# A change to a kernel

A Trainium2 kernel in Tile for eight cores. Each change is traced through the code before it is run; then its result is given, and at the end why.

## The inputs

From the reference program:

~~~python
kernel_name = 'mk_adaln_d2_jaxref_r4_4881b5'
~~~

The reference program's inputs, by name, type and shape, before any split over the cores:

~~~text
L0_attn_query: bfloat16 [4, 1024, 256]
L0_attn_Wq: bfloat16 [256, 256]
L0_attn_bq: bfloat16 [256]
L0_attn_Wk: bfloat16 [256, 256]
L0_attn_bk: bfloat16 [256]
L0_attn_Wv: bfloat16 [256, 256]
L0_attn_bv: bfloat16 [256]
L0_attn_Wo: bfloat16 [256, 256]
L0_attn_bo: bfloat16 [256]
L0_attn_conv_w: bfloat16 [16, 16, 3]
L0_attn_conv_b: bfloat16 [16]
L0_ffn_W_fc: bfloat16 [1024, 256]
L0_ffn_W_proj: bfloat16 [256, 1024]
L0_c: bfloat16 [4, 256]
L0_wmod: bfloat16 [256, 1536]
L1_attn_Wq: bfloat16 [256, 256]
L1_attn_bq: bfloat16 [256]
L1_attn_Wk: bfloat16 [256, 256]
L1_attn_bk: bfloat16 [256]
L1_attn_Wv: bfloat16 [256, 256]
L1_attn_bv: bfloat16 [256]
L1_attn_Wu: bfloat16 [256, 256]
L1_attn_bu: bfloat16 [256]
L1_attn_Wo: bfloat16 [256, 256]
L1_attn_bo: bfloat16 [256]
L1_attn_scale: bfloat16 [256]
L1_ffn_Wg: bfloat16 [256, 8]
L1_ffn_W1: bfloat16 [8, 256, 512]
L1_ffn_W2: bfloat16 [8, 256, 512]
L1_ffn_W3: bfloat16 [8, 512, 256]
L1_c: bfloat16 [4, 256]
L1_wmod: bfloat16 [256, 1536]
~~~

## The kernel

This version passes the check below. Parts that the changes do not touch are left out, as marked.

~~~python
import numpy as np
from concourse import mybir
import concourse.bass as bass
from concourse.masks import make_identity
F32 = mybir.dt.float32
F16 = mybir.dt.float16
BF = mybir.dt.bfloat16
FR = mybir.dt.float32r
A = mybir.ActivationFunctionType
O = mybir.AluOpType
AX = mybir.AxisListType.X
THETA = None
# ... lines 13 to 19 left out
def _thresholds():
    th = []
    for j in range(1, 6):
        lo, hi = 0.0, 4.0
        for _ in range(80):
            mid = 0.5 * (lo + hi)
            if _spike_count(mid) >= j:
                hi = mid
            else:
                lo = mid
        th.append(lo)
    return th
def input_shard_spec():
    b = ("core_a", "core_b")
    return {
# ... lines 35 to 42 stand in the diff
    nc = tc.nc
    out = outs[0]
    pe, act, dve, pool, sp = nc.tensor, nc.scalar, nc.vector, nc.gpsimd, nc.sync
    pid = nc.partition_id()
    hf = pid % 2
    table = np.zeros((8, 4), np.float32)
    for r in range(8):
        table[r] = [r % 2, 1 - r % 2, -(1 - r % 2), 0]
    flag_dram = nc.inline_tensor(table, name="flag_table")
    with (
        tc.sbuf_pool(name="const", bufs=1) as cp,
        tc.sbuf_pool(name="main", bufs=1) as mp,
        tc.sbuf_pool(name="work", bufs=2) as wp,
    ):
        _body(tc, nc, ins, outs[0], pid, hf, flag_dram, cp, mp, wp)
def _body(tc, nc, ins, out, pid, hf, flag_dram, cp, mp, wp):
    pe, act, dve, pool, sp = nc.tensor, nc.scalar, nc.vector, nc.gpsimd, nc.sync
    x_in = ins["L0_attn_query"]
    orecv = cp.tile([128, 8, 512], BF, name="orecv")
    srecv = cp.tile([128, 8, 256], BF, name="srecv")
    yrecv = [cp.tile([128, 8, 512], BF, name="yrecv%d" % i) for i in range(2)]
    kcm = tc.sbuf_pool(name="attk", bufs=1)
    kp = kcm.__enter__()
    scm = tc.sbuf_pool(name="stage0", bufs=1)
    s0 = scm.__enter__()
    xt = mp.tile([128, 8, 256], BF, name="xt")
    sp.dma_start(out=xt[:, 0:4, :], in_=x_in[0, bass.ds(hf * 512, 512), :].rearrange("(j p) e -> p j e", p=128))
    sp.dma_start(out=xt[:, 4:8, :], in_=x_in[0, bass.ds(512 - hf * 512, 512), :].rearrange("(j p) e -> p j e", p=128))
    def load(name, shape, src, eng=sp, dtype=BF, pool_=cp):
        t = pool_.tile(shape, dtype, name=name)
        eng.dma_start(out=t[:], in_=src)
        return t
    def stash(dst, src, eng=sp):
        eng.dma_start(out=dst, in_=src)
# ... lines 77 to 105 stand in the diff
    bvu1 = cp.tile([1, 512], BF, name="bvu1")
    sp.dma_start(out=bvu1[:, 0:256], in_=ins["L1_attn_bv"][:].rearrange("(a p) -> a p", a=1))
    sp.dma_start(out=bvu1[:, 256:512], in_=ins["L1_attn_bu"][:].rearrange("(a p) -> a p", a=1))
    bo1 = load("bo1", [1, 256], ins["L1_attn_bo"][:].rearrange("(a p) -> a p", a=1))
# ... lines 110 to 135 stand in the diff
    bmask = cp.tile([128, 4, 32], F32, name="bmask")
    pool.memset(bmask[:], 1.0)
    pool.affine_select(out=bmask[:], in_=bmask[:], pattern=[[-32, 4], [0, 32]], compare_op=O.is_ge, fill=0.0, base=0, channel_multiplier=1)
    pool.affine_select(out=bmask[:], in_=bmask[:], pattern=[[32, 4], [0, 32]], compare_op=O.is_ge, fill=0.0, base=31, channel_multiplier=-1)
    def rstd_of(var_ap, n, tag):
        v = wp.tile([128, 8], F32, name="rv_" + tag, tag="rv")
        r = wp.tile([128, 8], F32, name="rr_" + tag, tag="rr", bufs=4)
        pool.tensor_scalar(v[:, :n], var_ap, 1e-5, 1.0, op0=O.add, op1=O.mult)
        pool.tensor_tensor(r[:, :n], v[:, :n], phalf[:, :n], op=O.pow)
        return r
    def stats(src, mv):
# ... lines 147 to 354 stand in the diff
            for m in range(2):
                for n in range(2):
# ... lines 357 to 363 stand in the diff
            for kb in range(8):
                pe.transpose(ps[:, kb * 128 : kb * 128 + 128], P[i][:, kb * 128 : kb * 128 + 128], id16[:])
            PT[i] = ap.tile([128, 1024], F16, name="PT", tag="PT")
            if i % 2:
                dve.tensor_copy(PT[i][:], ps[:])
            else:
                act.activation(PT[i][:], ps[:], A.Copy)
# ... lines 371 to 401 stand in the diff
    x2 = mp.tile([128, 4, 256], F32, name="x2")
    x3 = mp.tile([128, 4, 256], F32, name="x3")
    theta = _thresholds()
    def norm_T(pp, x, cols, ci, dst, tag):
        for j in range(4):
            m_ = wp.tile([128, 2], F32, name="mv" + tag, tag="mvn", bufs=4)
            stats(x[:, j, :], m_[:])
            r = rstd_of(m_[:, 1:2], 1, tag + str(j))
            xn_ = wp.tile([128, 256], F16, name="xn" + tag, tag="xnn", bufs=4)
            dve.tensor_scalar(xn_[:], x[:, j, :], m_[:, 0:1], r[:, 0:1], op0=O.subtract, op1=O.mult)
            pt = pp.tile([128, 2, 128], F16, name="ptn" + tag, tag="ptn")
            for k in range(2):
                pe.transpose(pt[:, k, :], xn_[:, k * 128 : k * 128 + 128], id16[:])
            for k in range(2):
                act.activation(dst[:, k, j * 128 : j * 128 + 128], pt[:, k, :], A.Identity, scale=cols[:, ci + 2 + k : ci + 3 + k], bias=cols[:, ci + k : ci + k + 1])
    with tc.psum_pool(name="ps2", bufs=2) as pp:
        orot = mp.tile([128, 512], F16, name="orot")
        peer = orecv[:].rearrange("p (b h) f -> p b h f", h=2)
        dve.tensor_copy(orot[:].bitcast(BF), peer[:, bass.ds(pid // 2, 1), bass.ds(1 - hf, 1), :].rearrange("p a b f -> p (a b f)"))
        OT = mp.tile([128, 2, 512], F16, name="OT")
        for j in range(4):
# ... lines 423 to 435 stand in the diff
            for k in range(2):
                pe.matmul(ph[:], lhsT=wfcT[:, k, f * 128 : f * 128 + 128], rhs=h2[:, k, :], start=k == 0, stop=k == 1)
            rl = wp.tile([128, 512], F16, name="rl", tag="rl", bufs=3)
            act.activation(rl[:], ph[:], A.Relu)
            dve.tensor_tensor(hid[:, f, :], rl[:], rl[:], op=O.mult)
        gb5 = cp.tile([128, 256], F32, name="gb5")
        dve.tensor_scalar(gb5[:], gate0[:, 256:512], 0.2, None, op0=O.mult)
        for j in range(4):
            py = pp.tile([128, 256], F32, name="py", tag="px")
            for f in range(8):
                pe.matmul(py[:], lhsT=hid[:, f, j * 128 : j * 128 + 128], rhs=wpjT[:, f, :], start=f == 0, stop=f == 7)
            cnt = wp.tile([128, 256], BF, name="cnt", tag="cnt")
            dve.tensor_scalar(cnt[:], py[:], theta[0], None, op0=O.is_gt)
            for t in theta[1:]:
                dve.scalar_tensor_tensor(cnt[:], py[:], t, cnt[:], op0=O.is_gt, op1=O.add)
# ... lines 451 to 463 stand in the diff
        dve.tensor_copy(bqf[:, 2:4], bk1[:])
        dve.tensor_scalar(bqm[:], bqf[:], -1.0, None, op0=O.add)
        h3 = mp.tile([128, 2, 512], F16, name="h3")
        norm_T(pp, x2, cols1, 0, h3, "b")
    fcm.__exit__(None, None, None)
    l1cm = tc.sbuf_pool(name="l1", bufs=2, reuse_waits="tile")
    wp = l1cm.__enter__()
    q1 = wp.tile([128, 2, 512], F16, name="q1", bufs=1)
    k1 = wp.tile([128, 2, 512], F16, name="k1", bufs=1)
# ... lines 473 to 476 left out
        tc.psum_pool(name="psA", bufs=1) as pE,
        tc.psum_pool(name="psB", bufs=2) as pp,
        tc.psum_pool(name="psC", bufs=1) as pS,
    ):
        for i, (w, dst) in enumerate(((l1T["Wk"], k1), (l1T["Wq"], q1))):
            bi = 2 if i == 0 else 0
            for m in range(2):
                ps = pp.tile([128, 512], F32, name="pqk", tag="b")
# ... lines 485 to 491 left out
        for j in range(4):
            ps = pp.tile([128, 512], F32, name="pvu", tag="b")
# ... lines 494 to 497 left out
        for j in range(4):
            pt = pp.tile([128, 2, 128], F16, name="ptk", tag="b")
# ... lines 500 to 508 left out
        cc.remote_dma_broadcast_einops(srecv[:], St[:, 3].rearrange("p m f -> p (m f)"), remote_sem=cc.sems[1], repeat="R p f -> S p R f")
        cc.wait_inc(cc.sems[1], 16, acquire=[srecv[:]])
        Rm = wp.tile([128, 2, 128], BF, name="Rm", bufs=1)
        first = srecv[:].rearrange("p (b h) f -> p b h f", h=2)[:, :, 0, :]
# ... lines 513 to 527 left out
        for j in range(4):
# ... lines 529 to 548 left out
            pool.tensor_tensor(rm[:, 0:1], ss[:, 1:2], half[:], op=O.pow)
            dve.tensor_scalar(rm[:, 0:1], rm[:, 0:1], 1e-8, None, op0=O.add)
            dve.reciprocal(rm[:, 1:2], rm[:, 0:1])
            dve.scalar_tensor_tensor(z[:, j, :], po[:], rm[:, 1:2], vu[:, j, 256:512], op0=O.mult, op1=O.mult)
        zT = wp.tile([128, 2, 512], F16, name="zT", bufs=1)
        for j in range(4):
            pt = pp.tile([128, 2, 128], F16, name="ptz", tag="b")
            for m in range(2):
                pe.transpose(pt[:, m, :], z[:, j, m * 128 : m * 128 + 128], id16[:])
# ... lines 558 to 565 stand in the diff
    h4 = mp.tile([128, 2, 512], F16, name="h4")
    acc = mp.tile([128, 4, 256], F32, name="acc")
    with (
        tc.psum_pool(name="psH", bufs=2) as pH,
        tc.psum_pool(name="psY", bufs=2) as pY,
        tc.psum_pool(name="psG", bufs=1) as pG,
    ):
        norm_T(pG, x3, cols1, 4, h4, "c")
# ... lines 574 to 593 left out
        for e in range(8):
            g = wp.tile([128, 4, 512], F16, name="moeg", tag="moeg")
            for f in range(4):
                pa = pH.tile([128, 512], F32, name="pa", tag="pa")
                pb = pH.tile([128, 512], F32, name="pbm", tag="pb")
# ... lines 599 to 614 left out
        for g2 in range(2):
# ... lines 616 to 619 left out
            cc.remote_dma_broadcast_einops(yrecv[g2][:], ys[:, 2 * g2 : 2 * g2 + 2].rearrange("p j e -> p (j e)"), remote_sem=cc.sems[2 + g2], repeat="R p f -> S p R f")
        for g2 in range(2):
            cc.wait_inc(cc.sems[2 + g2], 16, acquire=[yrecv[g2][:]])
            dst = out[:, :, :].rearrange("b (h g j p) e -> g p (b h) j e", h=2, g=2, j=2, p=128)[g2]
            src = yrecv[g2][:].rearrange("p r (j e) -> p r j e", j=2)
# ... lines 625 to 629 left out
~~~

## The check

Each version is built for the chip and then run in the instruction-level simulator with its race detector on. The run must end, and the outputs must be finite and agree with the reference within bounds. A version can fail by a data race, a semaphore race, a deadlock, NaN or inf, wrong values, a read of memory that it has not written, or a refusal by the build. The simulator fills memory that was never written with NaN and refuses most reads of bytes that still belong to an earlier tile. Tile gives a tile its slot at its first write; tiles of one tag take their slots in the order in which the code first writes them, while other ready work may be reordered; a deadlock over slots is found when the kernel is built. The race detector takes semaphore waits and drains, with what follows from them, as order. Queue order serves between TensorE's matmuls and transposes, except in the row-tile case below; on another engine it does not order a compute instruction's write after an earlier compute instruction's read, whatever the distance. It also counts as data races, when nothing orders them, two engines on one PSUM bank and 32-partition quadrant, reads included; two matmuls from different row tiles of one tiling mode into one bank and quadrant; and two Pool instructions in which different Q7 cores both read or both write the same 16 partitions, the cores being counted from each operand's start partition. A wait on an engine's compute instruction covers its earlier compute instructions. Most reads of SBUF or PSUM bytes last written under another tensor's name are refused, padding included.

## Change 1, to the kernel above

~~~diff
--- before.py
+++ after.py
@@ -35,8 +35,6 @@
         "L0_attn_query": (b, None, None),
         "L0_c": (b, None),
         "L1_c": (b, None),
-        "L0_attn_Wv": ("hbm", None),
-        "L0_attn_bv": ("hbm",),
         "L0_attn_conv_w": ("hbm", None, None),
     }
 def kernel(tc, ins, outs):
@@ -77,29 +75,30 @@
         return dst
     def part(t, lo_, a):
         return lambda f: t[:].rearrange("p r f -> p (r f)")[:, lo_ : lo_ + a * f].rearrange("p (a f) -> p a f", a=a)
-    c0 = load("c0", [128, 2], ins["L0_c"][0].rearrange("(a p) -> p a", p=128))
-    wm0 = stash(part(orecv, 0, 2)(1536), ins["L0_wmod"][:, :].rearrange("(a p) f -> p a f", p=128))
+    c0 = load("c0", [128, 2], ins["L0_c"][0].rearrange("(a p) -> p a", p=128), act)
+    wm0a = stash(part(orecv, 0, 2)(512), ins["L0_wmod"][:, 0:512].rearrange("(a p) f -> p a f", p=128), act)
+    wk = load("wk", [128, 2, 256], ins["L0_attn_Wk"][:, :].rearrange("(a p) f -> p a f", p=128), act, pool_=s0)
     wq = load("wq", [128, 2, 256], ins["L0_attn_Wq"][:, :].rearrange("(a p) f -> p a f", p=128), act, pool_=s0)
-    wk = load("wk", [128, 2, 256], ins["L0_attn_Wk"][:, :].rearrange("(a p) f -> p a f", p=128), act, pool_=s0)
-    wv = load("wv", [128, 256], ins["L0_attn_Wv"][:, :], act, pool_=s0)
+    cw = load("cw", [16, 8, 3], ins["L0_attn_conv_w"][:, :, :].rearrange("o h t -> h o t"))
     flg = cp.tile([128, 4], F32, name="flg")
     sp.dma_start(out=flg[:], in_=flag_dram[bass.ds(pid, 1), :].broadcast_to([128, 4]))
-    cw = load("cw", [16, 8, 3], ins["L0_attn_conv_w"][:, :, :].rearrange("o h t -> h o t"))
+    bk0 = load("bk0", [128, 2], ins["L0_attn_bk"][:].rearrange("(a p) -> p a", p=128))
     bq0 = load("bq0", [128, 2], ins["L0_attn_bq"][:].rearrange("(a p) -> p a", p=128))
-    bk0 = load("bk0", [128, 2], ins["L0_attn_bk"][:].rearrange("(a p) -> p a", p=128))
-    bv0 = load("bv0", [1, 128], ins["L0_attn_bv"][:].rearrange("(a p) -> a p", a=1))
+    wv = s0.tile([128, 2, 256], BF, name="wv")
+    bv0 = cp.tile([128, 2], BF, name="bv0")
+    for i in range(2):
+        rows = bass.ds(hf * 128 if i == 0 else 128 - hf * 128, 128)
+        sp.dma_start(out=wv[:, i, :], in_=ins["L0_attn_Wv"][rows, :])
+        sp.dma_start(out=bv0[:, i : i + 1], in_=ins["L0_attn_bv"][rows].rearrange("(p a) -> p a", a=1))
+    wm0b = stash(part(orecv, 1024, 2)(1024), ins["L0_wmod"][:, 512:1536].rearrange("(a p) f -> p a f", p=128))
     bo0 = load("bo0", [1, 256], ins["L0_attn_bo"][:].rearrange("(a p) -> a p", a=1))
-    wo = s0.tile([128, 2, 256], BF, name="wo")
+    wo = cp.tile([128, 2, 256], BF, name="wo")
     wo_src = ins["L0_attn_Wo"]
     sp.dma_start(out=wo[:, :, 0:128], in_=wo_src[:, bass.ds(hf * 128, 128)].rearrange("(a p) f -> p a f", p=128))
     sp.dma_start(out=wo[:, :, 128:256], in_=wo_src[:, bass.ds(128 - hf * 128, 128)].rearrange("(a p) f -> p a f", p=128))
     wfc = stash(part(yrecv[0], 0, 8)(256), ins["L0_ffn_W_fc"][:, :].rearrange("(a p) f -> p a f", p=128))
     wpj = stash(part(yrecv[0], 2048, 2)(1024), ins["L0_ffn_W_proj"][:, :].rearrange("(a p) f -> p a f", p=128))
     c1 = load("c1", [128, 2], ins["L1_c"][0].rearrange("(a p) -> p a", p=128))
-    wm1 = stash(part(yrecv[1], 0, 2)(1536), ins["L1_wmod"][:, :].rearrange("(a p) f -> p a f", p=128))
-    l1w = {}
-    for i, n in enumerate(("Wq", "Wk", "Wv", "Wu", "Wo")):
-        l1w[n] = stash(part(srecv, 512 * i, 2)(256) if i < 4 else part(yrecv[1], 3072, 2)(256), ins["L1_attn_" + n][:, :].rearrange("(a p) f -> p a f", p=128))
     bq1 = load("bq1", [128, 2], ins["L1_attn_bq"][:].rearrange("(a p) -> p a", p=128))
     bk1 = load("bk1", [128, 2], ins["L1_attn_bk"][:].rearrange("(a p) -> p a", p=128))
     sc1 = load("sc1", [128, 2], ins["L1_attn_scale"][:].rearrange("(a p) -> p a", p=128))
@@ -110,26 +109,39 @@
     wg = load("wg", [128, 2, 8], ins["L1_ffn_Wg"][:, :].rearrange("(a p) f -> p a f", p=128))
     mw1 = cp.tile([128, 8, 2, 512], BF, name="mw1")
     mw2 = cp.tile([128, 8, 2, 512], BF, name="mw2")
-    mw3 = cp.tile([128, 8, 4, 256], BF, name="mw3")
     for h in range(2):
         e = slice(4 * h, 4 * h + 4)
         sp.dma_start(out=mw1[:, e], in_=ins["L1_ffn_W1"][e].rearrange("x (a p) f -> p x a f", p=128))
         sp.dma_start(out=mw2[:, e], in_=ins["L1_ffn_W2"][e].rearrange("x (a p) f -> p x a f", p=128))
-        sp.dma_start(out=mw3[:, e], in_=ins["L1_ffn_W3"][e].rearrange("x (a p) f -> p x a f", p=128))
+    QT = kp.tile([128, 2, 1024], FR, name="QT")
+    Kp = kp.tile([128, 2, 2, 514], F32, name="Kp")
+    V = kp.tile([128, 8, 8, 17], F16, name="V")
+    xT = s0.tile([128, 2, 1024], BF, name="xT")
+    rbc = s0.tile([128, 1024], F32, name="rbc")
+    wt = cp.tile([128, 2, 24], F32, name="wt")
+    wfcT = cp.tile([128, 2, 1024], BF, name="wfcT")
+    wpjT = cp.tile([128, 8, 256], BF, name="wpjT")
+    woTg = cp.tile([128, 2, 256], F16, name="woTg")
+    l1T = {n: cp.tile([128, 2, 256], BF, name="l1T" + n) for n in ("Wq", "Wk")}
+    l1vuT = cp.tile([128, 2, 512], BF, name="l1vuT")
+    l1oT = cp.tile([128, 2, 256], F16, name="l1oT")
+    sched = tc.manual_schedule()
+    sched.__enter__()
     id32 = cp.tile([128, 128], F32, name="id32")
+    id16 = cp.tile([128, 128], F16, name="id16")
+    idb = cp.tile([128, 128], BF, name="idb")
     make_identity(nc, id32[:])
-    id16 = cp.tile([128, 128], F16, name="id16")
+    dve.tensor_copy(idb[:], id32[:])
     dve.tensor_copy(id16[:], id32[:])
-    idb = cp.tile([128, 128], BF, name="idb")
-    dve.tensor_copy(idb[:], id32[:])
     phalf = cp.tile([128, 8], F32, name="phalf")
     pool.memset(phalf[:], -0.5)
-    ones_row = cp.tile([1, 128], BF, name="ones_row")
-    pool.memset(ones_row[:], 1.0)
     sel = cp.tile([16, 256], BF, name="sel")
     pool.memset(sel[:], 1.0)
     pool.affine_select(out=sel[:], in_=sel[:], pattern=[[1, 256]], compare_op=O.is_ge, fill=0.0, base=0, channel_multiplier=-16)
     pool.affine_select(out=sel[:], in_=sel[:], pattern=[[-1, 256]], compare_op=O.is_ge, fill=0.0, base=15, channel_multiplier=16)
+    ones_row = cp.tile([1, 128], F16, name="ones_row")
+    pool.memset(ones_row[:], 1.0)
+    pool.memset(V[:], 1.0)
     cmask = cp.tile([128, 128], F32, name="cmask")
     pool.memset(cmask[:], 1.0)
     pool.affine_select(out=cmask[:], in_=cmask[:], pattern=[[1, 128]], compare_op=O.is_ge, fill=0.0, base=0, channel_multiplier=-1)
@@ -147,208 +159,238 @@
         st = wp.tile([128, 6], F32, name="bst", tag="bst", bufs=4)
         dve.bn_stats(st[:], src)
         dve.bn_aggr(mv, st[:])
+    def vcopy(d, s):
+        dve.tensor_copy(d, s)
+    def acopy(d, s):
+        act.activation(d, s, A.Copy)
     def silu_col(c, tag):
         t = cp.tile([128, 2], F32, name="sct" + tag)
         cf = cp.tile([128, 2], F32, name="scf" + tag)
         s = cp.tile([128, 2], F32, name="scs" + tag)
+        s2 = cp.tile([128, 2, 2], F16, name="scp" + tag)
         act.activation(t[:], c[:], A.Tanh, scale=0.5)
         dve.tensor_scalar(cf[:], c[:], 0.5, None, op0=O.mult)
         dve.scalar_tensor_tensor(s[:], t[:], 1.0, cf[:], op0=O.add, op1=O.mult)
-        s16 = cp.tile([128, 2], F16, name="sch" + tag)
-        dve.tensor_copy(s16[:], s[:])
-        return s, s16
-    def modulation(pp, c, wm, tag):
-        s, s16 = silu_col(c, tag)
-        pc = pp.tile([128, 8], F32, name="pc" + tag, tag="small")
-        for i, v in enumerate((0, 1, 3, 4)):
+        dve.tensor_copy(s2[:, 0, :], s[:])
+        dve.tensor_tensor(s2[:, 1, :], s[:], s2[:, 0, :], op=O.subtract)
+        return s2
+    def columns(ps, s2, wsl, vs, tag):
+        n = 2 * len(vs)
+        for i, v in enumerate(vs):
             for hh in range(2):
                 for k in range(2):
-                    pe.matmul(pc[:, 2 * i + hh : 2 * i + hh + 1], lhsT=wm[:, k, v * 256 + hh * 128 : v * 256 + hh * 128 + 128],
-                              rhs=s16[:, k : k + 1], start=k == 0, stop=k == 1)
-        cols = cp.tile([128, 8], F32, name="cols" + tag)
-        dve.tensor_copy(cols[:], pc[:])
-        dve.tensor_scalar(cols[:, 2:4], pc[:, 2:4], 1.0, None, op0=O.add)
-        dve.tensor_scalar(cols[:, 6:8], pc[:, 6:8], 1.0, None, op0=O.add)
-        wgf = s0.tile([128, 2, 512], F32, name="wgf" + tag, tag="wgf", bufs=1)
-        pool.tensor_copy(wgf[:, :, 0:256], wm[:, :, 512:768])
-        pool.tensor_copy(wgf[:, :, 256:512], wm[:, :, 1280:1536])
-        sb = s0.tile([128, 2, 128], F32, name="scb" + tag, tag="scb")
+                    pe.matmul(ps[:, 2 * i + hh : 2 * i + hh + 1], lhsT=wsl(v)[:, k, hh * 128 : hh * 128 + 128],
+                              rhs=s2[:, 0, k : k + 1], start=k == 0, stop=k == 1)
+        cols = cp.tile([128, n], F32, name="cols" + tag)
+        dve.tensor_copy(cols[:], ps[:, 0:n])
+        for i in range(1, len(vs), 2):
+            dve.tensor_scalar(cols[:, 2 * i : 2 * i + 2], ps[:, 2 * i : 2 * i + 2], 1.0, None, op0=O.add)
+        return cols
+    def gates(ps, s2, wsl, tag, scratch):
+        for g_, v in enumerate((2, 5)):
+            i = 0
+            for z_ in range(2):
+                for k in range(2):
+                    pe.matmul(ps[:, g_ * 256 : g_ * 256 + 256], lhsT=s2[:, z_, k : k + 1].to_broadcast([128, 128]), rhs=wsl(v)[:, k, :], start=i == 0, stop=i == 3)
+                    i += 1
+        g = cp.tile([128, 512], F32, name="gate" + tag)
+        ab = scratch.tile([128, 512], F32, name="gab" + tag, tag="gab", bufs=1)
+        act.activation(ab[:], ps[:], A.Abs, scale=2.0)
+        dve.tensor_scalar(g[:], ps[:], 0.0, 0.5, op0=O.is_ge, op1=O.subtract)
+        dve.scalar_tensor_tensor(g[:], ab[:], 0.5, g[:], op0=O.max, op1=O.mult)
+        return g
+    pcm = tc.psum_pool(name="ps0", bufs=2)
+    pp = pcm.__enter__()
+    def transpose_x(n):
+        ps = pp.tile([128, 2, 4, 128], BF, name="trx", tag="trw")
         for k in range(2):
-            dve.tensor_copy(sb[:, k, :], s[:, k : k + 1].to_broadcast([128, 128]))
-        pg = pp.tile([128, 512], F32, name="pg" + tag, tag="small")
-        for k in range(2):
-            pe.matmul(pg[:], lhsT=sb[:, k, :], rhs=wgf[:, k, :], start=k == 0, stop=k == 1)
-        g = cp.tile([128, 512], F32, name="gate" + tag)
-        ab = s0.tile([128, 512], F32, name="gab" + tag, tag="gab", bufs=1)
-        act.activation(ab[:], pg[:], A.Abs, scale=2.0)
-        dve.tensor_scalar(g[:], pg[:], 0.0, 0.5, op0=O.is_ge, op1=O.subtract)
-        dve.scalar_tensor_tensor(g[:], ab[:], 0.5, g[:], op0=O.max, op1=O.mult)
-        return cols, g
-    hi = s0.tile([128, 2, 1024], F16, name="hi")
-    lo = s0.tile([128, 2, 1024], F16, name="lo")
-    QT = kp.tile([128, 2, 1024], FR, name="QT")
-    Kp = kp.tile([128, 2, 2, 514], F32, name="Kp")
-    V = kp.tile([128, 8, 8, 17], F16, name="V")
-    pool.memset(V[:], 1.0)
-    wqT = cp.tile([128, 2, 256], BF, name="wqT")
-    wkT = cp.tile([128, 2, 256], BF, name="wkT")
-    wvT = cp.tile([128, 2, 128], BF, name="wvT")
-    wt = cp.tile([128, 2, 24], F32, name="wt")
-    wfcT = cp.tile([128, 2, 1024], BF, name="wfcT")
-    wpjT = cp.tile([128, 8, 256], BF, name="wpjT")
-    woTg = cp.tile([128, 2, 256], F16, name="woTg")
-    l1T = {n: cp.tile([128, 2, 256], BF, name="l1T" + n) for n in ("Wq", "Wk")}
-    l1vuT = cp.tile([128, 2, 512], BF, name="l1vuT")
-    l1oT = cp.tile([128, 2, 256], F16, name="l1oT")
-    xb = mp.tile([128, 4, 256], F32, name="xb")
-    with tc.psum_pool(name="ps0", bufs=2) as pp:
-        def transw(dsts, blocks, copy):
-            ps = pp.tile([128, 8, 128], BF, name="trw", tag="trw")
-            for i, b in enumerate(blocks):
-                pe.transpose(ps[:, i, :], b, idb[:])
-            for d, sl in dsts:
-                copy(d, ps[:, sl, :])
-        def vcopy(d, s):
-            dve.tensor_copy(d, s)
-        def acopy(d, s):
-            act.activation(d, s, A.Copy)
-        transw([(wkT[:].rearrange("p k (a f) -> p (k a) f", a=2), slice(0, 4)), (wqT[:].rearrange("p k (a f) -> p (k a) f", a=2), slice(4, 8))],
-               [wk[:, a, k * 128 : k * 128 + 128] for k in range(2) for a in range(2)]
-               + [wq[:, a, k * 128 : k * 128 + 128] for k in range(2) for a in range(2)], acopy)
-        transw([(wvT[:], slice(0, 2))], [wv[:, k * 128 : k * 128 + 128] for k in range(2)], acopy)
-        cols0, gate0 = modulation(pp, c0, wm0, "0")
-        pw = pp.tile([128, 2, 24], F32, name="pw", tag="small")
-        for m in range(2):
-            pe.matmul(pw[:, m, :], lhsT=sel[:, m * 128 : m * 128 + 128], rhs=cw[:].rearrange("h o t -> h (o t)"), start=True, stop=True)
-        dve.tensor_copy(wt[:], pw[:])
-        sa16 = cp.tile([128, 2], F16, name="sa16")
-        dve.tensor_copy(sa16[:], cols0[:, 0:2])
-        pb = pp.tile([128, 4], F32, name="pb", tag="small")
-        for i, w in enumerate((wqT, wkT)):
-            for m in range(2):
+            for jj in range(4):
+                pe.transpose(ps[:, k, jj, :], xt[:, 4 * n + jj, k * 128 : k * 128 + 128], idb[:])
+        acopy(xT[:, :, n * 512 : n * 512 + 512], ps[:].rearrange("p k j f -> p k (j f)"))
+    mv = cp.tile([128, 8, 2], F32, name="mv0")
+    r = cp.tile([128, 8], F32, name="r0")
+    r2 = cp.tile([128, 2, 8], F16, name="r2")
+    def x_stats(n):
+        js = slice(4 * n, 4 * n + 4)
+        for j in range(4 * n, 4 * n + 4):
+            stats(xt[:, j, :], mv[:, j, :])
+        pool.tensor_scalar(r[:, js], mv[:, js, 1], 1e-5, 1.0, op0=O.add, op1=O.mult)
+        pool.tensor_tensor(r[:, js], r[:, js], phalf[:, js], op=O.pow)
+    def r_split(n):
+        js = slice(4 * n, 4 * n + 4)
+        dve.tensor_copy(r2[:, 0, js], r[:, js])
+        dve.tensor_tensor(r2[:, 1, js], r[:, js], r2[:, 0, js], op=O.subtract)
+    def r_row(n):
+        pr = pp.tile([128, 512], F32, name="pr", tag="prj")
+        for j in range(4):
+            for z_ in range(2):
+                jj = 4 * n + j
+                pe.matmul(pr[:, j * 128 : j * 128 + 128], lhsT=r2[:, z_, jj : jj + 1].to_broadcast([128, 128]), rhs=id16[:], start=z_ == 0, stop=z_ == 1)
+        acopy(rbc[:, n * 512 : n * 512 + 512], pr[:])
+    rs = cp.tile([128, 2, 3, 2], F32, name="rs")
+    nmean = cp.tile([128, 3, 2], F32, name="nmean")
+    prow = pp.tile([128, 512], F32, name="prow", tag="prow", bufs=1)
+    def shift(i, w, a):
+        junk = s0.tile([128, 256], BF, name="wjunk", tag="wjunk", bufs=2)
+        dve.scalar_tensor_tensor(junk[:], prow[:, 0:256], 1.0, w[:, a, :], op0=O.mult, op1=O.mult, accum_out=rs[:, 1, i, a : a + 1])
+    def scaled(i, w, a):
+        wf = s0.tile([128, 256], F32, name="wf", tag="wf", bufs=4)
+        dve.scalar_tensor_tensor(wf[:], prow[:, 256:512], 1.0, w[:, a, :], op0=O.add, op1=O.mult, accum_out=rs[:, 0, i, a : a + 1])
+        dve.tensor_scalar(nmean[:, i, a : a + 1], rs[:, 0, i, a : a + 1], -1.0 / 256.0, None, op0=O.mult)
+        return wf
+    def part_hi(i, a, wf):
+        h = s0.tile([128, 256], F16, name="wh", tag="wh", bufs=4)
+        act.activation(h[:], wf[:], A.Identity, bias=nmean[:, i, a : a + 1])
+        return h
+    def part_lo(i, a, wf, h):
+        l = s0.tile([128, 256], F16, name="wl", tag="wl", bufs=4)
+        dve.scalar_tensor_tensor(l[:], wf[:], nmean[:, i, a : a + 1], h[:], op0=O.add, op1=O.subtract)
+        return l
+    def weight_parts(i, w):
+        wf = [scaled(i, w, a) for a in range(2)]
+        h = [part_hi(i, a, wf[a]) for a in range(2)]
+        l = [part_lo(i, a, wf[a], h[a]) for a in range(2)]
+        return h, l
+    def weight_T(i, parts):
+        ts = []
+        for z_ in range(2):
+            t = s0.tile([128, 2, 256], F16, name="wT%d%d" % (i, z_))
+            ps = pp.tile([128, 2, 2, 128], F16, name="trq", tag="trw")
+            for a in range(2):
                 for k in range(2):
-                    pe.matmul(pb[:, 2 * i + m : 2 * i + m + 1], lhsT=w[:, k, m * 128 : m * 128 + 128], rhs=sa16[:, k : k + 1], start=k == 0, stop=k == 1)
-        bqk = cp.tile([128, 4], F32, name="bqk")
-        dve.tensor_tensor(bqk[:, 0:2], pb[:, 0:2], bq0[:], op=O.add)
-        dve.tensor_scalar(bqk[:, 0:2], bqk[:, 0:2], 0.25, None, op0=O.mult)
-        dve.tensor_tensor(bqk[:, 2:4], pb[:, 2:4], bk0[:], op=O.add)
-        padc = cp.tile([128, 2, 2], F32, name="padc")
-        dve.tensor_scalar(padc[:, 0, :], bqk[:, 2:4], flg[:, 2:3], None, op0=O.mult)
-        dve.tensor_scalar(padc[:, 1, :], bqk[:, 2:4], flg[:, 0:1], -1.0, op0=O.mult, op1=O.mult)
-        mv = cp.tile([128, 8, 2], F32, name="mv0")
-        for j in range(8):
-            stats(xt[:, j, :], mv[:, j, :])
-        for n in range(2):
-            xn = s0.tile([128, 4, 256], F32, name="xn", tag="xn", bufs=2)
-            r = rstd_of(mv[:, 4 * n : 4 * n + 4, 1], 4, "n%d" % n)
-            for j in range(4):
-                jj = 4 * n + j
-                dve.tensor_scalar(xn[:, j, :], xt[:, jj, :], mv[:, jj, 0:1], r[:, j : j + 1], op0=O.subtract, op1=O.mult)
-            for k in range(2):
-                pt = pp.tile([128, 512], F32, name="ptx", tag="ptx")
-                for j in range(4):
-                    pe.transpose(pt[:, j * 128 : j * 128 + 128], xn[:, j, k * 128 : k * 128 + 128], id32[:])
-                s = slice(n * 512, n * 512 + 512)
-                act.activation(hi[:, k, s], pt[:], A.Copy, scale=cols0[:, 2 + k : 3 + k])
-                dve.scalar_tensor_tensor(lo[:, k, s], pt[:], cols0[:, 2 + k : 3 + k], hi[:, k, s], op0=O.mult, op1=O.subtract)
-        def project(w, m, n):
-            ps = pp.tile([128, 512], F32, name="prj", tag="prj")
-            i = 0
-            for src in (hi, lo):
-                for k in range(2):
-                    pe.matmul(ps[:], lhsT=w[:, k, m * 128 : m * 128 + 128], rhs=src[:, k, n * 512 : n * 512 + 512], start=i == 0, stop=i == 3)
-                    i += 1
-            return ps
-        for m in range(2):
-            for n in range(2):
-                ps = project(wkT, m, n)
-                act.activation(Kp[:, m, n, 1:513], ps[:], A.Copy)
-            for n, col, src, f, c in ((0, 0, (1, 512), 0, 0), (1, 513, (0, 1), 0, 0), (0, 513, (1, 1), 1, 1), (1, 0, (0, 512), 1, 1)):
-                dve.tensor_scalar(Kp[:, m, n, col : col + 1], Kp[:, m, src[0], src[1] : src[1] + 1], flg[:, f : f + 1], padc[:, c, m : m + 1], op0=O.mult, op1=O.add)
-        for n in (1, 0):
-            for m in range(2):
-                ps = project(wqT, m, n)
-                act.activation(QT[:, m, n * 512 : n * 512 + 512], ps[:], A.Identity, scale=0.25, bias=bqk[:, m : m + 1])
-        sab = cp.tile([128, 2, 128], F16, name="sab")
-        for k in range(2):
-            dve.tensor_copy(sab[:, k, :], cols0[:, k : k + 1].to_broadcast([128, 128]))
-        for j in range(8):
-            ps = pp.tile([128, 128], F32, name="prv", tag="prj")
-            for k in range(2):
-                pe.matmul(ps[:], lhsT=hi[:, k, j * 128 : j * 128 + 128], rhs=wvT[:, k, :], start=k == 0, stop=False)
-            for k in range(2):
-                pe.matmul(ps[:], lhsT=sab[:, k, :], rhs=wvT[:, k, :], start=False, stop=False)
-            pe.matmul(ps[:], lhsT=ones_row[:], rhs=bv0[:], start=False, stop=True)
-            act.activation(V[:, j, :, 0:16], ps[:].rearrange("p (o d) -> p o d", o=8), A.Copy)
-        Kc = {}
-        def conv(o, m, eng):
-            if m == 0:
-                Kc[o] = kp.tile([128, 2, 1024], FR, name="kc", tag="kc", bufs=3)
-            taps = [Kp[:, m, :, t : t + 512] for t in range(3)]
-            w = [wt[:, m, 3 * o + t : 3 * o + t + 1] for t in range(3)]
-            dst = Kc[o][:, m, :].rearrange("p (s f) -> p s f", s=2)
-            if eng is dve:
-                a = kp.tile([128, 2, 512], F32, name="cva", tag="cva", bufs=1)
-                dve.tensor_scalar(a[:], taps[0], w[0], None, op0=O.mult)
-                dve.scalar_tensor_tensor(a[:], taps[1], w[1], a[:], op0=O.mult, op1=O.add)
-                dve.scalar_tensor_tensor(dst, taps[2], w[2], a[:], op0=O.mult, op1=O.add)
-            else:
-                a = kp.tile([128, 2, 512], F32, name="cpa", tag="cpa", bufs=1)
-                b = kp.tile([128, 2, 512], F32, name="cpb", tag="cpb", bufs=1)
-                pool.tensor_scalar(a[:], taps[0], w[0], 0.0, op0=O.mult, op1=O.add)
-                pool.tensor_scalar(b[:], taps[1], w[1], 0.0, op0=O.mult, op1=O.add)
-                pool.tensor_tensor(a[:], a[:], b[:], op=O.add)
-                pool.tensor_scalar(b[:], taps[2], w[2], 0.0, op0=O.mult, op1=O.add)
-                pool.tensor_tensor(dst, a[:], b[:], op=O.add)
-        for o in range(2):
-            for m in range(2):
-                conv(o, m, dve)
-        pbo = pp.tile([128, 256], F32, name="pbo", tag="small")
-        pe.matmul(pbo[:], lhsT=ones_row[:], rhs=bo0[:], start=True, stop=True)
-        tg = s0.tile([128, 256], F32, name="tg0", tag="tg")
-        dve.tensor_tensor(tg[:], pbo[:], gate0[:, 0:256], op=O.mult)
-        for j in range(4):
-            dve.tensor_tensor(xb[:, j, :], xt[:, j, :], tg[:], op=O.add)
-        pso = pp.tile([128, 8, 128], BF, name="trw", tag="trw")
-        for a in range(2):
-            for k in range(2):
-                pe.transpose(pso[:, k * 2 + a, :], wo[:, a, k * 128 : k * 128 + 128], idb[:])
-        for k in range(2):
-            dve.tensor_tensor(woTg[:, k, :], pso[:, 2 * k : 2 * k + 2, :].rearrange("p a f -> p (a f)"), gate0[:, 0:256], op=O.mult)
-        for k in range(2):
-            transw([(wfcT[:, k, :].rearrange("p (a f) -> p a f", a=8), slice(0, 8))], [wfc[:, a, k * 128 : k * 128 + 128] for a in range(8)], acopy)
-        for a in range(2):
-            transw([(wpjT[:, :, a * 128 : a * 128 + 128], slice(0, 8))], [wpj[:, a, f * 128 : f * 128 + 128] for f in range(8)], acopy)
-        transw([(l1T[n][:].rearrange("p k (a f) -> p (k a) f", a=2), slice(4 * i, 4 * i + 4)) for i, n in enumerate(("Wq", "Wk"))],
-               [l1w[n][:, a, k * 128 : k * 128 + 128] for n in ("Wq", "Wk") for k in range(2) for a in range(2)], acopy)
-        transw([(l1vuT[:].rearrange("p k (i a f) -> p (k i a) f", i=2, a=2), slice(0, 8))],
-               [l1w[n][:, a, k * 128 : k * 128 + 128] for k in range(2) for n in ("Wv", "Wu") for a in range(2)], acopy)
-        cols1, gate1 = modulation(pp, c1, wm1, "1")
-        pso = pp.tile([128, 8, 128], BF, name="trw3", tag="trw")
-        for k in range(2):
-            for a in range(2):
-                pe.transpose(pso[:, k * 2 + a, :], l1w["Wo"][:, a, k * 128 : k * 128 + 128], idb[:])
-        sc1f = cp.tile([128, 2], F32, name="sc1f")
-        dve.tensor_copy(sc1f[:], sc1[:])
-        for k in range(2):
-            dve.scalar_tensor_tensor(l1oT[:, k, :], pso[:, 2 * k : 2 * k + 2, :].rearrange("p a f -> p (a f)"), sc1f[:, k : k + 1], gate1[:, 0:256], op0=O.mult, op1=O.mult)
+                    pe.transpose(ps[:, k, a, :], parts[z_][a][:, k * 128 : k * 128 + 128], id16[:])
+            (vcopy if z_ else acopy)(t[:].rearrange("p k (a f) -> p (k a) f", a=2), ps[:].rearrange("p k a f -> p (k a) f"))
+            ts.append(t)
+        return ts
+    def project(w, m, n):
+        ps = pp.tile([128, 512], F32, name="prj", tag="prj")
+        i = 0
+        for z_ in range(2):
+            for k in range(2):
+                pe.matmul(ps[:], lhsT=w[z_][:, k, m * 128 : m * 128 + 128], rhs=xT[:, k, n * 512 : n * 512 + 512], start=i == 0, stop=i == 3)
+                i += 1
+        return ps
+    def k_out(m, n):
+        ps = project(wkT, m, n)
+        dve.tensor_tensor(Kp[:, m, n, 1:513], ps[:], rbc[:, n * 512 : n * 512 + 512], op=O.mult)
+    def k_pads(m):
+        for n, col, src, f, c in ((0, 0, (1, 512), 0, 0), (1, 513, (0, 1), 0, 0), (0, 513, (1, 1), 1, 1), (1, 0, (0, 512), 1, 1)):
+            act.activation(Kp[:, m, n, col : col + 1], Kp[:, m, src[0], src[1] : src[1] + 1], A.Identity, scale=flg[:, f : f + 1], bias=padc[:, c, m : m + 1])
+    def q_scale(m, n):
+        ps = project(wqT, m, n)
+        qf = s0.tile([128, 512], F32, name="qf", tag="qf", bufs=2)
+        dve.tensor_tensor(qf[:], ps[:], rbc[:, n * 512 : n * 512 + 512], op=O.mult)
+        act.activation(QT[:, m, n * 512 : n * 512 + 512], qf[:], A.Identity, scale=0.25, bias=bq[:, m : m + 1])
+    Kc = {}
+    def conv_steps(o, m, eng):
+        if m == 0:
+            Kc[o] = kp.tile([128, 2, 1024], FR, name="kc", tag="kc", bufs=4)
+        taps = [Kp[:, m, :, t : t + 512] for t in range(3)]
+        w = [wt[:, m, 3 * o + t : 3 * o + t + 1] for t in range(3)]
+        dst = Kc[o][:, m, :].rearrange("p (s f) -> p s f", s=2)
+        if eng is dve:
+            a = kp.tile([128, 2, 512], F32, name="cva", tag="cva", bufs=2)
+            first = (lambda: act.activation(a[:], taps[1], A.Copy, scale=w[1])) if o == 0 else (lambda: dve.tensor_scalar(a[:], taps[1], w[1], None, op0=O.mult))
+            return [
+                first,
+                lambda: dve.scalar_tensor_tensor(a[:], taps[0], w[0], a[:], op0=O.mult, op1=O.add),
+                lambda: dve.scalar_tensor_tensor(dst, taps[2], w[2], a[:], op0=O.mult, op1=O.add),
+            ]
+        a = kp.tile([128, 2, 512], F32, name="cpa", tag="cpa", bufs=1)
+        b = kp.tile([128, 2, 512], F32, name="cpb", tag="cpb", bufs=1)
+        return [
+            lambda: pool.tensor_scalar(a[:], taps[0], w[0], 0.0, op0=O.mult, op1=O.add),
+            lambda: pool.tensor_scalar(b[:], taps[1], w[1], 0.0, op0=O.mult, op1=O.add),
+            lambda: pool.tensor_tensor(a[:], a[:], b[:], op=O.add),
+            lambda: pool.tensor_scalar(b[:], taps[2], w[2], 0.0, op0=O.mult, op1=O.add),
+            lambda: pool.tensor_tensor(dst, a[:], b[:], op=O.add),
+        ]
+    def conv(o, m, eng):
+        for f in conv_steps(o, m, eng):
+            f()
+    s_0 = silu_col(c0, "0")
+    x_stats(0)
+    transpose_x(0)
+    for k in range(2):
+        pe.matmul(prow[:], lhsT=s_0[:, 0, k : k + 1].to_broadcast([128, 128]), rhs=wm0a[:, k, :], start=k == 0, stop=k == 1)
+    transpose_x(1)
+    kparts = weight_parts(1, wk)
+    x_stats(1)
+    wkT = weight_T(1, kparts)
+    for a in range(2):
+        shift(1, wk, a)
+    bk = cp.tile([128, 2], F32, name="bk")
+    dve.tensor_tensor(bk[:], rs[:, 1, 1, :], bk0[:], op=O.add)
+    padc = cp.tile([128, 2, 2], F32, name="padc")
+    dve.tensor_scalar(padc[:, 0, :], bk[:], flg[:, 2:3], None, op0=O.mult)
+    dve.tensor_scalar(padc[:, 1, :], bk[:], flg[:, 0:1], -1.0, op0=O.mult, op1=O.mult)
+    pw = pp.tile([128, 2, 24], F32, name="pw", tag="small", bufs=1)
+    for m in range(2):
+        pe.matmul(pw[:, m, :], lhsT=sel[:, m * 128 : m * 128 + 128], rhs=cw[:].rearrange("h o t -> h (o t)"), start=True, stop=True)
+    r_split(0)
+    r_row(0)
+    r_split(1)
+    r_row(1)
+    dve.tensor_copy(wt[:], pw[:])
+    k_out(0, 0)
+    k_out(0, 1)
+    k_pads(0)
+    qparts = weight_parts(0, wq)
+    c00 = conv_steps(0, 0, dve)
+    c01 = conv_steps(0, 1, dve)
+    c00[0]()
+    k_out(1, 0)
+    k_out(1, 1)
+    k_pads(1)
+    c00[1]()
+    c01[0]()
+    c00[2]()
+    wqT = weight_T(0, qparts)
+    for a in range(2):
+        shift(0, wq, a)
+    bq = cp.tile([128, 2], F32, name="bq")
+    dve.tensor_tensor(bq[:], rs[:, 1, 0, :], bq0[:], op=O.add)
+    dve.tensor_scalar(bq[:], bq[:], 0.25, None, op0=O.mult)
+    q_scale(0, 1)
+    q_scale(1, 1)
+    c01[1]()
+    c01[2]()
+    wvT = s0.tile([128, 2, 128], F16, name="wvT")
+    wf = scaled(2, wv, 0)
+    vh = part_hi(2, 0, wf)
+    psv = pp.tile([128, 2, 128], F16, name="trv", tag="trw")
+    for k in range(2):
+        pe.transpose(psv[:, k, :], vh[:, k * 128 : k * 128 + 128], id16[:])
+    acopy(wvT[:], psv[:])
+    for j2 in range(4):
+        ps = pp.tile([128, 2, 128], F32, name="prv", tag="prj")
+        for jj in range(2):
+            j = 2 * j2 + jj
+            for k in range(2):
+                pe.matmul(ps[:, jj, :], lhsT=xT[:, k, j * 128 : j * 128 + 128], rhs=wvT[:, k, :], start=k == 0, stop=k == 1)
+            act.activation(V[:, j, :, 0:16], ps[:, jj, :].rearrange("p (o d) -> p o d", o=8), A.Copy, scale=r[:, j : j + 1])
+    q_scale(0, 0)
+    q_scale(1, 0)
+    for a in range(2):
+        shift(2, wv, a)
+    cv = cp.tile([128, 2], F32, name="cv")
+    dve.tensor_tensor(cv[:], rs[:, 1, 2, :], bv0[:], op=O.add)
+    pcm.__exit__(None, None, None)
     scm.__exit__(None, None, None)
-    cc_cm = tc.collective(replica_groups=[list(range(8))], shared_outs=[orecv[:], srecv[:], yrecv[0][:], yrecv[1][:]], sems=4)
-    cc = cc_cm.__enter__()
-    for o in range(2, 8):
-        for m in range(2):
-            conv(o, m, pool)
     Oo = mp.tile([128, 4, 8, 16], F16, name="Oo")
     Own = mp.tile([128, 4, 8, 16], F16, name="Own")
     ORDER = [4, 5, 6, 7, 0, 1, 2, 3]
     units = [(o, q) for o in range(8) for q in ORDER]
+    w0 = lambda v: wm0b[:, :, v * 256 - 512 : v * 256 - 256]
+    late = {}
     with (
-        tc.psum_pool(name="psS", bufs=2) as pS,
-        tc.psum_pool(name="psT", bufs=2) as pT,
-        tc.psum_pool(name="psO", bufs=2) as pO,
-        tc.sbuf_pool(name="att", bufs=3) as ap,
+        tc.psum_pool(name="psS", bufs=3, reuse_waits="tile") as pS,
+        tc.psum_pool(name="psT", bufs=1, reuse_waits="tile") as pT,
+        tc.psum_pool(name="psO", bufs=1, reuse_waits="tile") as pO,
+        tc.sbuf_pool(name="att", bufs=3, reuse_waits="tile") as ap,
     ):
         P, PT, OP = {}, {}, {}
+        Obank = pO.tile([128, 2, 8, 17], F32, name="Obank")
         def scores(i):
             o, q = units[i]
             S = pS.tile([128, 1024], F32, name="S", tag="S")
@@ -357,7 +399,9 @@
                     pe.matmul(S[:, n * 512 : n * 512 + 512], lhsT=QT[:, m, q * 128 : q * 128 + 128], rhs=Kc[o][:, m, n * 512 : n * 512 + 512], start=m == 0, stop=m == 1)
             nm = ap.tile([128, 1], F32, name="nm", tag="nm", bufs=4)
             dve.tensor_reduce(nm[:], S[:], axis=AX, op=O.max, negate=True)
-            P[i] = ap.tile([128, 1024], F16, name="P", tag="P")
+            return S, nm
+        def expo(i, S, nm):
+            P[i] = ap.tile([128, 1024], F16, name="P", tag="P", bufs=4)
             act.activation(P[i][:], S[:], A.Exp, bias=nm[:])
         def transp(i):
             ps = pT.tile([128, 1024], F16, name="pt", tag="pt")
@@ -371,31 +415,81 @@
             del P[i]
         def av(i):
             o, q = units[i]
-            if q == 4:
-                OP[o] = pO.tile([128, 8, 17], F32, name="op", tag="op")
             for kb in range(8):
-                pe.matmul(OP[o][:, q, :], lhsT=PT[i][:, kb * 128 : kb * 128 + 128], rhs=V[:, kb, o, :], start=kb == 0, stop=kb == 7)
+                pe.matmul(Obank[:, o % 2, q, :], lhsT=PT[i][:, kb * 128 : kb * 128 + 128], rhs=V[:, kb, o, :], start=kb == 0, stop=kb == 7)
             del PT[i]
+        def norm_o(i):
+            o, q = units[i]
             if q in (7, 3):
                 g = 4 if q == 7 else 0
                 rc = ap.tile([128, 4], F32, name="rc", tag="rc")
-                dve.reciprocal(rc[:], OP[o][:, g : g + 4, 16])
+                dve.reciprocal(rc[:], Obank[:, o % 2, g : g + 4, 16])
                 dst = Oo if q == 7 else Own
-                dve.tensor_tensor(dst[:, :, o, :], OP[o][:, g : g + 4, 0:16], rc[:].unsqueeze(2).to_broadcast([128, 4, 16]), op=O.mult)
+                dve.tensor_tensor(dst[:, :, o, :], Obank[:, o % 2, g : g + 4, 0:16], rc[:].unsqueeze(2).to_broadcast([128, 4, 16]), op=O.mult)
+        def side_w(dsts, blocks, copy):
+            ps = pT.tile([128, 8, 128], BF, name="ptw", tag="pt")
+            for i, b in enumerate(blocks):
+                pe.transpose(ps[:, i, :], b, idb[:])
+            copy(dsts, ps)
+        def side_gate():
+            late["gate0"] = gates(pT.tile([128, 512], F32, name="ptg", tag="pt"), s_0, w0, "0", ap)
+        def side_cols():
+            late["cols0"] = columns(pT.tile([128, 8], F32, name="ptc", tag="pt"), s_0, w0, (3, 4), "0")
+        def side_wo():
+            def out_(d, ps):
+                for k in range(2):
+                    dve.tensor_tensor(woTg[:, k, :], ps[:, 2 * k : 2 * k + 2, :].rearrange("p a f -> p (a f)"), late["gate0"][:, 0:256], op=O.mult)
+            side_w(None, [wo[:, a, k * 128 : k * 128 + 128] for k in range(2) for a in range(2)], out_)
+            late["gbo"] = cp.tile([1, 256], F16, name="gbo")
+            dve.tensor_tensor(late["gbo"][:], bo0[:], late["gate0"][0:1, 0:256], op=O.mult)
+        def side_fc(k, copy):
+            side_w(wfcT[:, k, :].rearrange("p (a f) -> p a f", a=8), [wfc[:, a, k * 128 : k * 128 + 128] for a in range(8)], lambda d, ps: copy(d, ps[:]))
+        def side_pj(a, copy):
+            side_w(wpjT[:, :, a * 128 : a * 128 + 128], [wpj[:, a, f * 128 : f * 128 + 128] for f in range(8)], lambda d, ps: copy(d, ps[:]))
+        side = {6: side_gate, 9: side_cols, 12: side_wo, 15: lambda: side_fc(0, acopy), 18: lambda: side_fc(1, vcopy), 21: lambda: side_pj(0, acopy), 24: lambda: side_pj(1, vcopy)}
+        for o in (1, 2, 3):
+            for m in range(2):
+                conv(o, m, pool)
         n = len(units)
         for i in range(n + 3):
-            if i < n:
-                scores(i)
+            if i in (8, 16, 24):
+                o = {8: 5, 16: 6, 24: 7}[i]
+                if i == 8:
+                    c4 = [f for m in range(2) for f in conv_steps(4, m, dve)]
+                for m in range(2):
+                    conv(o, m, pool)
+            if 8 <= i < 32 and i % 4 == 3:
+                c4.pop(0)()
+            if i == 26:
+                cc_cm = tc.collective(replica_groups=[list(range(8))], shared_outs=[orecv[:], srecv[:], yrecv[0][:], yrecv[1][:]], sems=4)
+                cc = cc_cm.__enter__()
+            sc = scores(i) if i < n else None
+            if 0 <= i - 3 < n:
+                av(i - 3)
+                norm_o(i - 3)
             if 0 <= i - 2 < n:
                 transp(i - 2)
-            if 0 <= i - 3 < n:
-                av(i - 3)
+            if sc:
+                expo(i, *sc)
+            if i in side:
+                side[i]()
             if i - 3 == n - 5:
                 cc.remote_dma_broadcast_einops(orecv[:], Oo[:].rearrange("p j o d -> p (j o d)").bitcast(BF), remote_sem=cc.sems[0], repeat="R p f -> S p R f")
                 cc.wait_inc(cc.sems[0], 16, acquire=[orecv[:]])
+    sched.__exit__(None, None, None)
+    cols0, gate0, gbo = late["cols0"], late["gate0"], late["gbo"]
     kcm.__exit__(None, None, None)
     lcm = tc.sbuf_pool(name="late", bufs=1, reuse_waits="tile")
     mp = lcm.__enter__()
+    l1w = {n: mp.tile([128, 2, 256], BF, name="l1" + n) for n in ("Wk", "Wq", "Wv", "Wu", "Wo")}
+    wm1 = mp.tile([128, 2, 1536], BF, name="wm1")
+    sp.dma_start(out=wm1[:], in_=ins["L1_wmod"][:, :].rearrange("(a p) f -> p a f", p=128))
+    for n, t in l1w.items():
+        sp.dma_start(out=t[:], in_=ins["L1_attn_" + n][:, :].rearrange("(a p) f -> p a f", p=128))
+    mw3 = mp.tile([128, 8, 4, 256], BF, name="mw3")
+    for h in range(2):
+        e = slice(4 * h, 4 * h + 4)
+        sp.dma_start(out=mw3[:, e], in_=ins["L1_ffn_W3"][e].rearrange("x (a p) f -> p x a f", p=128))
     fcm = tc.sbuf_pool(name="ffn", bufs=2, reuse_waits="tile")
     wp = fcm.__enter__()
     x1 = mp.tile([128, 4, 256], F32, name="x1")
@@ -423,13 +517,15 @@
             pt = pp.tile([128, 2, 128], F16, name="pto", tag="ptn")
             pe.transpose(pt[:, 0, :], Own[:, j].rearrange("p o d -> p (o d)"), id16[:])
             pe.transpose(pt[:, 1, :], orot[:, j * 128 : j * 128 + 128], id16[:])
-            act.activation(OT[:, :, j * 128 : j * 128 + 128], pt[:], A.Copy)
+            for k in range(2):
+                act.activation(OT[:, k, j * 128 : j * 128 + 128], pt[:, k, :], A.Identity, bias=cv[:, k : k + 1])
             px = pp.tile([128, 256], F32, name="px", tag="px")
             for k in range(2):
-                pe.matmul(px[:], lhsT=OT[:, k, j * 128 : j * 128 + 128], rhs=woTg[:, k, :], start=k == 0, stop=k == 1)
-            dve.tensor_tensor(x1[:, j, :], px[:], xb[:, j, :], op=O.add)
+                pe.matmul(px[:], lhsT=OT[:, k, j * 128 : j * 128 + 128], rhs=woTg[:, k, :], start=k == 0, stop=False)
+            pe.matmul(px[:], lhsT=ones_row[:], rhs=gbo[:], start=False, stop=True)
+            dve.tensor_tensor(x1[:, j, :], px[:], xt[:, j, :], op=O.add)
         h2 = mp.tile([128, 2, 512], F16, name="h2")
-        norm_T(pp, x1, cols0, 4, h2, "a")
+        norm_T(pp, x1, cols0, 0, h2, "a")
         hid = wp.tile([128, 8, 512], BF, name="hid", bufs=1)
         for f in range(8):
             ph = pp.tile([128, 512], F32, name="ph", tag="ph")
@@ -451,13 +547,28 @@
             sg = wp.tile([128, 256], F32, name="sg", tag="sg")
             dve.tensor_tensor(sg[:], cnt[:], gb5[:], op=O.mult)
             dve.tensor_tensor(x2[:, j, :], sg[:], x1[:, j, :], op=O.add)
-        pbo = pp.tile([128, 256], F32, name="pbo1", tag="px")
-        pe.matmul(pbo[:], lhsT=ones_row[:], rhs=bo1[:], start=True, stop=True)
-        tg = wp.tile([128, 256], F32, name="tg1", tag="tg", bufs=1)
-        dve.tensor_tensor(tg[:], pbo[:], gate1[:, 0:256], op=O.mult)
-        x2b = mp.tile([128, 4, 256], F32, name="x2b")
-        for j in range(4):
-            dve.tensor_tensor(x2b[:, j, :], x2[:, j, :], tg[:], op=O.add)
+        def transw(dst, blocks, copy):
+            ps = pp.tile([128, 8, 128], BF, name="trw", tag="ptn")
+            for i, b in enumerate(blocks):
+                pe.transpose(ps[:, i, :], b, idb[:])
+            if copy:
+                copy(dst, ps[:, 0 : len(blocks), :])
+            return ps
+        for n in ("Wk", "Wq"):
+            transw(l1T[n][:].rearrange("p k (a f) -> p (k a) f", a=2), [l1w[n][:, a, k * 128 : k * 128 + 128] for k in range(2) for a in range(2)], acopy)
+        transw(l1vuT[:].rearrange("p k (i a f) -> p (k i a) f", i=2, a=2),
+               [l1w[n][:, a, k * 128 : k * 128 + 128] for k in range(2) for n in ("Wv", "Wu") for a in range(2)], acopy)
+        s_1 = silu_col(c1, "1")
+        w1 = lambda v: wm1[:, :, v * 256 : v * 256 + 256]
+        cols1 = columns(pp.tile([128, 8], F32, name="pc1", tag="px"), s_1, w1, (0, 1, 3, 4), "1")
+        gate1 = gates(pp.tile([128, 512], F32, name="pg1", tag="ph"), s_1, w1, "1", wp)
+        pso = transw(None, [l1w["Wo"][:, a, k * 128 : k * 128 + 128] for k in range(2) for a in range(2)], None)
+        sc1f = cp.tile([128, 2], F32, name="sc1f")
+        dve.tensor_copy(sc1f[:], sc1[:])
+        for k in range(2):
+            dve.scalar_tensor_tensor(l1oT[:, k, :], pso[:, 2 * k : 2 * k + 2, :].rearrange("p a f -> p (a f)"), sc1f[:, k : k + 1], gate1[:, 0:256], op0=O.mult, op1=O.mult)
+        gbo1 = cp.tile([1, 256], F16, name="gbo1")
+        dve.tensor_tensor(gbo1[:], bo1[:], gate1[0:1, 0:256], op=O.mult)
         bqf = cp.tile([128, 4], F32, name="bqf")
         bqm = cp.tile([128, 4], F32, name="bqm")
         dve.tensor_copy(bqf[:, 0:2], bq1[:])
@@ -558,8 +669,9 @@
             act.activation(zT[:, :, j * 128 : j * 128 + 128], pt[:], A.Copy)
             px = pp.tile([128, 256], F32, name="px3", tag="b")
             for m in range(2):
-                pe.matmul(px[:], lhsT=zT[:, m, j * 128 : j * 128 + 128], rhs=l1oT[:, m, :], start=m == 0, stop=m == 1)
-            dve.tensor_tensor(x3[:, j, :], px[:], x2b[:, j, :], op=O.add)
+                pe.matmul(px[:], lhsT=zT[:, m, j * 128 : j * 128 + 128], rhs=l1oT[:, m, :], start=m == 0, stop=False)
+            pe.matmul(px[:], lhsT=ones_row[:], rhs=gbo1[:], start=False, stop=True)
+            dve.tensor_tensor(x3[:, j, :], px[:], x2[:, j, :], op=O.add)
     l1cm.__exit__(None, None, None)
     mcm = tc.sbuf_pool(name="moe", bufs=2, reuse_waits="tile")
     wp = mcm.__enter__()
~~~

### Trace

1. Hunks in order.
- Input specs: `L0_attn_Wv` and `L0_attn_bv` are no longer sharded; both row halves are loaded with `bass.ds(hf * 128 ...)`.
- Loads: `wm0` is split into `wm0a`/`wm0b` inside `orecv`; `wo` moves to `cp`; layer-1 weights and `mw3` move to the late pool.
- Hoisted tiles, then `tc.manual_schedule()` around the rest of layer 0.
- Stage 0 is rewritten: `rbc`, `prow`, `weight_parts`, `weight_T`, `conv_steps`. PSUM tags are `trw`, `prj`, `prow`, `small`; SBUF tags include `wf`, `wh`, `wl`, `kc` (bufs=4), `cva`.
- Attention: `psS` bufs=3, `psT` bufs=1, `psO` with one `Obank`; convolutions and side work are spread over the loop; the collective opens at i = 26.
- Layer-0 output uses `cv` and `gbo`; layer-1 preparation moves after the FFN; `gbo1` replaces `x2b`.

2. PSUM room. `ps0`: `trw` is 2*4*128*2 = 2048 bytes, one bank, two slots; `prj` two; `prow` one; `small` one. That is 6 banks. Attention: S is 4096 bytes, two banks, times 3 = 6; `pt` 1024*2 = one bank; `Obank` 2*8*17*4 = 1088 bytes, one bank. The total is exactly 8, so it fits.

3. Does sharing `Obank` between all accumulation groups lose sums? Each `av` runs eight matmuls into `Obank[:, o % 2, q, :]`, kb 0 with start, with no other group open in that bank. The Trainium skill, PSUM page, states that first_mm clears bits over the bank and not data. Finished columns therefore survive, and the reads in `norm_o` see them. DVE reads against PE writes of the same tensor are serialised per bank. Closed.

4. Stage-0 arithmetic and writers. `scaled` forms w*(1+scale) and its row sum; `nmean` is -sum/256; centring the weight row stands in for subtracting the mean of x. `r` multiplies the result through `rbc` or `scale=r[:, j : j + 1]`. `r[:, 4:8]` is written by `x_stats(1)` before `r_split(1)`. `wf`, `wh`, `wl` hold four slots: two for K, two for Q; the V tile takes a slot whose K readers (`part_lo`, `weight_T`) stand earlier. The pads of `Kp` are written by `k_pads(m)` before `c00[1]` or `c01[0]` reads columns 0 and 513; `c00[0]` uses `taps[1]`, columns 1 to 512, already written by `k_out(0, 0)` and `k_out(0, 1)`. No unwritten read shows here.

5. Broadcast staging. `wm0b` lies in `orecv`, last read by `side_gate` at i = 6 and `side_cols` at i = 9; `wfc` and `wpj` in `yrecv[0]` are last read at i = 24. The collective opens at i = 26, after all of them. `gbo` is written at i = 12, after `gate0` at i = 6. Closed by those indices.

6. Tag `kc`, four slots. First writes: `conv_steps(0, 0, dve)` writes `Kc[0]` in `c00[2]`, slot 0. Before the loop, `for o in (1, 2, 3)` writes `Kc[1]`, `Kc[2]`, `Kc[3]`, slots 1, 2, 3. Readers: scores(0..7) read `Kc[0]`, scores(8..15) `Kc[1]`, scores(16..23) `Kc[2]`, scores(24..31) `Kc[3]`, scores(32..39) `Kc[4]`, scores(40..47) `Kc[5]`.

7. Trip i = 8. `c4 = [f for m in range(2) for f in conv_steps(4, m, dve)]` calls `kp.tile` for `Kc[4]` but writes nothing. The same trip runs `conv(5, m, pool)`, whose fifth step writes `Kc[5]`. Since a slot is given at first write, `Kc[5]` takes slot 0, freed by scores(7). Trip 16: `conv(6, m, pool)` takes slot 1, freed by scores(15).

8. When is `Kc[4]` first written? `if 8 <= i < 32 and i % 4 == 3: c4.pop(0)()` pops at 11, 15, 19, 23, 27, 31. The first two pops write only `a` (tag `cva`). The third, at i = 19, is `dve.scalar_tensor_tensor(dst, taps[2], ...)` with dst in `Kc[4]`. It stands before `scores(19)`.

9. Which slot is free at i = 19? Slot 0 holds `Kc[5]`, unread until i = 40; slot 1 `Kc[6]`, unread until 48; slot 2 `Kc[2]`, still needed by scores(19..23); slot 3 `Kc[3]`, needed until 31. None is free. The earliest release follows scores(23).

10. Can scores(23) happen while DVE stands at that write? In manual order, `dve.tensor_reduce(nm[:], S[:] ...)` of trip 19 follows the write on DVE. S has three slots: those of trips 19, 20 and 21 may be filled at best; trip 22 needs the slot of 19, released by `expo(19)`, which needs `nm(19)`. PE also meets `av` and `transp`, whose `PT` copies for odd units are on DVE. So scores(23) waits for DVE, and DVE waits for scores(23). The cycle closes.

11. Could reordering rescue it? The rule lets other ready work move ahead of a tile that waits for a slot, which could run reduces 19 to 23 first. The block, however, lies between `sched.__enter__()` and `sched.__exit__`, a manual schedule, whose name and carefully interleaved pops imply the written order. The builder's own handling of it is not printed; that is the residual doubt.

12. Remaining places, briefly. `l1w`, `wm1`, `mw3` are loaded into the late pool before use; `ones_row` is F16 and matches `gbo` and `gbo1` as matmul operands. `cv` is built from both row halves, own first, matching the order of `Own` and `orot`. No competing fault is seen.

13. Weighing: the only fault found is the fifth simultaneous `kc` tile at i = 19, on every trace of the written order, and it would be found at build before any run. The forecast is a deadlock over slots.

Verdict before the run: it deadlocks (chance of passing: 17 in 100).

### Result

The version deadlocked.

~~~text
concourse.bass_interp.DeadlockException: Deadlock detected!
Tile kc_755 (needed by I-1148, InstTensorScalarPtr from kernel.py::297) is waiting for a slot of tag 'kc' (without tag= or offset=, a tile's tag is its name) of pool 'attk' (bufs=4); all of that tag's slots are held by kc_1036, kc_530, kc_545, kc_758.
If the tiles on a line above must be live at the same time, raise bufs= for their tag or give some of them another tag.
Core 0, ins I-1155, InstTensorReduce from kernel.py::401 deadlocked waiting for instruction I-1148, InstTensorScalarPtr from kernel.py::297 to start in instruction I-1155
Core 0, ins I-1174, InstTensorCopy from kernel.py::412 deadlocked waiting for instruction I-1155, InstTensorReduce from kernel.py::401 to start in instruction I-1174
Core 0, ins I-1176, InstActivation from kernel.py::405 deadlocked waiting for instruction I-1155, InstTensorReduce from kernel.py::401 to complete in instruction I-1176
Core 0, ins I-1183, InstTensorReduce from kernel.py::401 deadlocked waiting for instruction I-1155, InstTensorReduce from kernel.py::401 to start in instruction I-1183
Core 0, ins I-1183, InstTensorReduce from kernel.py::401 deadlocked waiting for instruction I-1174, InstTensorCopy from kernel.py::412 to start in instruction I-1183
Core 0, ins I-1184, InstMatmult from kernel.py::419 deadlocked waiting for instruction I-1174, InstTensorCopy from kernel.py::412 to complete in instruction I-1184
Core 0, ins I-1185, InstMatmult from kernel.py::419 deadlocked waiting for instruction I-1174, InstTensorCopy from kernel.py::412 to complete in instruction I-1185
Core 0, ins I-1185, InstMatmult from kernel.py::419 deadlocked waiting for instruction I-1184, InstMatmult from kernel.py::419 to start in instruction I-1185
Core 0, ins I-1186, InstMatmult from kernel.py::419 deadlock
~~~

## Trying a fix

Steps 6 to 10 found it: kc_755 is `Kc[4]`, first written by I-1148 in trip 19; kc_758 and kc_1036 are `Kc[5]` and `Kc[6]`, kc_530 and kc_545 `Kc[2]` and `Kc[3]`. I-1155 is that trip's reduce. Starting Pool convolutions one group later leaves `Kc[4]` a slot without more memory.

~~~diff
--- before.py
+++ after.py
@@ -453,8 +453,8 @@
         n = len(units)
         for i in range(n + 3):
-            if i in (8, 16, 24):
-                o = {8: 5, 16: 6, 24: 7}[i]
-                if i == 8:
-                    c4 = [f for m in range(2) for f in conv_steps(4, m, dve)]
+            if i == 8:
+                c4 = [f for m in range(2) for f in conv_steps(4, m, dve)]
+            if i in (16, 24, 32):
+                o = {16: 5, 24: 6, 32: 7}[i]
                 for m in range(2):
                     conv(o, m, pool)
~~~

First writes come at trips 16, 19, 24 and 32 for `Kc[5]`, `Kc[4]`, `Kc[6]` and `Kc[7]`; their slots are freed by scores(7), (15), (23) and (31), all earlier in the written order. At most four tiles are live, and each convolution still precedes its readers at 32, 40, 48 and 56. No space is added. `Kc[7]` is now written after the collective opens, as before the change. A fault hidden behind the deadlock remains the main risk. Chance of passing: 81 in 100.

The patched version passed the check.

The run confirms that the new trips of first write remove the deadlock and that the check finds no second fault behind it; the patched version was not run on a chip. The patch cures the fault for the check. It gives up eight trips of lead for each of the convolutions of `Kc[5]`, `Kc[6]` and `Kc[7]`. Raising `bufs=4` of tag `kc` to 5 is another place to mend, but no run shows that the space suffices.

## Why change 1 failed

The rule that decides the case is Tile's slot rule, stated with the check: a tile takes its slot at its first write, not at its `tile()` call. So `Kc[4]`, made at trip 8, holds nothing until the third pop, and tiles that are read later can take the freed slots first.

Before the change, `for o in range(2):` and then `for o in range(2, 8):` wrote the convolutions in the order in which the attention loop reads them, all under Tile's own scheduling. With three slots, each tile after the third waited for an earlier one whose readers did not depend on it.

On a chip. The build stops while the instructions are being ordered, so no program exists and nothing reaches a chip.

The trace in hindsight. The forecast of the trace was right, by the right cause; steps 8 to 10 decided it. Step 1 is false in "around the rest of layer 0": `sched.__exit__` stands right after the attention loop, before layer 0's output projection and FFN.

Step 4 is false in "before `c00[1]` or `c01[0]` reads columns 0 and 513": `c00[1]` reads 0 to 511, `c00[2]` reads 2 to 513, and `c01[0]`, with o == 0, reads 1 to 512.

Step 10 is false in "those of trips 19, 20 and 21 may be filled at best": at trip 20 `av(17)` stands before `scores(21)` and waits for the DVE copy of `PT`, so of those three S tiles the ones of trips 19 and 20 are filled. The cycle closes all the same.

Step 11 rested on a guess about the manual schedule. The message settles it, since the reduce waits for the blocked write to start.

To carry over. When the writes of several tiles of one tag are spread out under a manual schedule, list the tiles by the trip of their first write, not of their `tile()` call, and check that each finds a slot whose last reader needs nothing that is queued behind that write on the writing engine.
